# A change to a kernel

A Trainium2 kernel in raw Bass. Each change is traced through the code before it is run; then its result is given, and at the end why.

## The inputs

From the reference program:

~~~python
kernel_name = 'mk_xattn_ffn_d2_seqx_r4_b0ce83'
~~~

The reference program's inputs, by name, type and shape:

~~~text
x: float32 [16, 128, 256]
ctx_768: float32 [16, 128, 192]
L0_xattn_ln1_g: float32 [256]
L0_xattn_ln1_b: float32 [256]
L0_xattn_ln2_g: float32 [192]
L0_xattn_ln2_b: float32 [192]
L0_xattn_Wq: float32 [256, 256]
L0_xattn_bq: float32 [256]
L0_xattn_Wk: float32 [192, 256]
L0_xattn_bk: float32 [256]
L0_xattn_Wv: float32 [192, 256]
L0_xattn_bv: float32 [256]
L0_xattn_Wo: float32 [256, 256]
L0_xattn_bo: float32 [256]
L0_ffn_slot_init: float32 [64, 256]
L0_ffn_slot_scale: float32 [64, 1]
L0_ffn_w1: float32 [128, 512]
L0_ffn_b1: float32 [128]
L0_ffn_w2: float32 [64, 128]
L0_ffn_b2: float32 [64]
L0_ffn_gru_wih: float32 [768, 256]
L0_ffn_gru_whh: float32 [768, 256]
L0_ffn_gru_bih: float32 [768]
L0_ffn_gru_bhh: float32 [768]
L0_ffn_wv: float32 [256, 256]
L0_ffn_bv: float32 [256]
L0_ffn_wo: float32 [256, 256]
L0_ffn_bo: float32 [256]
L0_ffn_tau: float32 [1]
L1_xattn_Wq: float32 [256, 256]
L1_xattn_bq: float32 [256]
L1_xattn_Wk: float32 [192, 256]
L1_xattn_bk: float32 [256]
L1_xattn_Wv: float32 [192, 256]
L1_xattn_bv: float32 [256]
L1_xattn_W1: float32 [256, 512]
L1_xattn_b1: float32 [512]
L1_xattn_W2: float32 [512, 256]
L1_xattn_b2: float32 [256]
L1_ffn_gate_w: float32 [8, 256]
L1_ffn_w13_weight: float32 [8, 1024, 256]
L1_ffn_w2_weight: float32 [8, 256, 512]
~~~

## The kernel

This version passes the check below. Parts that the changes do not touch are left out, as marked.

~~~python
from contextlib import ExitStack
import numpy as np
import concourse.bass as bass
from concourse import mybir
F32 = mybir.dt.float32
ALU = mybir.AluOpType
ACT = mybir.ActivationFunctionType
AXX = mybir.AxisListType.X
P = 128
B, S, D = 16, 128, 256
DC = 192
KD = D // P
GB = 4
GT = GB * S
NG = B // GB
# ... lines 16 to 50 left out
def build(nc, x_d, ctx_d, ctxT_d, keep_d, fold_d, rows_d, w13_d, w2_d, xh_d, out_d):
    with ExitStack() as stack:
        def sb(name, shape, dt=F32):
            return stack.enter_context(nc.sbuf_tensor(name, shape, dt))
# ... lines 55 to 77 left out
        def row(name):
            at, n = ROWS[name]
            return rows[:, at:at + n]
        assert FOLD_N <= 6 * 1024
        ident, ones = kept("ident"), kept("ones")
        qk = sb("qk", [P, KD, D])
        vo = sb("vo", [P, KD, D])
        vo_row = sb("vo_row", [P, D])
        q_col = sb("q_col", [P, KD])
        u_col = sb("u_col", [P, KD])
        w_col = sb("w_col", [P, KD])
        spread = sb("spread", [P, 2 * KD, P])
        slots = sb("slots", [P, KD, NSLOT])
        slot_mean = sb("slot_mean", [P, KD])
        b1_col = sb("b1_col", [P, 1])
        inv_tau = sb("inv_tau", [P, 1])
        ab1_col = sb("ab1_col", [P, H1 // P])
        b_rz = sb("b_rz", [P, 6])
        gh = sb("gh", [P, 6, NSLOT])
        fvo = sb("fvo", [P, KD, D])
        fvo_row = sb("fvo_row", [P, D])
        a, b, c, d, e, f, XT0, X0, XH0 = (carve(1024) for _ in range(9))
        KT, Q1, YT = (carve(1024).rearrange("p (t n) -> p t n", t=KD) for _ in range(3))
        X0, XH0 = (v.rearrange("p (t n) -> p t n", t=GB) for v in (X0, XH0))
        X1, XH3, X4, XH4 = (sb(t, [P, GB, D]) for t in ("X1", "XH3", "X4", "XH4"))
        V1 = sb("V1", [P, GB, 2, D])
        spare_hf = sb("HF", [P, H1 // P * GT])
        spare_ot = sb("OT", [P, KD * GT])
        def split(v, t):
            return v.rearrange("p (t n) -> p t n", t=t)
        HF, OT, xT0 = split(spare_hf[:, :], H1 // P), split(spare_ot[:, :], KD), split(XT0, KD)
        xT1 = sb("xT1", [P, KD, GT])
        C = split(a[:, 0:GB * DC], GB)
        CH, CT, Q, V = split(b, GB), split(c, KD), split(d, KD), split(e, GB)
        PR, PT = split(f[:, 0:512], GB), split(f[:, 512:1024], GB)
        HT = f[:, 0:512]
        LG, LK, EX, MK = (split(a[:, 256 * n:256 * n + 256], GB) for n in range(4))
        AL, RW = split(b[:, 0:256], GB), b[:, 256:512]
        AT = b[:, 512:1024].rearrange("p (h o n) -> p h o n", h=2, o=2)
        GI, NN = split(c[:, 0:512], KD), split(c[:, 512:1024], KD)
        RZ = split(d, 2)
        DF, SN = split(e[:, 0:512], KD), split(e[:, 512:1024], KD)
        SV = split(f[:, 512:1024], 2)
        KB = [split(ring[:, 1024 * n:1024 * n + HT4 * S], HT4) for n in range(2)]
        PP = [split(ring[:, 1024 * n:1024 * n + 1024], HT8) for n in range(2, 4)]
        PQ = [split(ring[:, 1024 * n:1024 * n + 1024], HT8) for n in range(4, 6)]
        norms = ("xh", "ch", "xh2", "xh3", "xh4")
# ... lines 125 to 130 stand in the diff
        sm = sb("sm", [P, GB])
        m8 = sb("m8", [P, GB, 8])
        mx = [sb(f"mx{n}", [P, HT8]) for n in range(2)]
        rc = [sb(f"rc{n}", [P, P]) for n in range(2)]
        gl = sb("gl", [P, B, NE])
        PICKS = NPICK * B
        BF16 = mybir.dt.bfloat16
        hot = ring[:, 0:PICKS * P // 2].bitcast(BF16).rearrange("p (k n) -> p k n", k=PICKS)
        hot_tile = ring[:, PICKS * P // 2:PICKS * P // 2 + PICKS * NT].bitcast(BF16).rearrange("p (k v t) -> p k v t", k=PICKS, v=2)
        cmp1, cmp2 = (V1[:, 2 * h:2 * h + 2, :, :].rearrange("p t o n -> p (t o n)") for h in range(2))
        spare = ([XH3[:, n // 2, n % 2 * P:(n % 2 + 1) * P] for n in range(2 * GB)]
                 + [ring[:, 4864 + P * n:4864 + P * (n + 1)] for n in range(2 * GB)])
        prob, masked, first, second, picked, sums, sums2, total, place, work = (v.rearrange("p (b e) -> p b e", b=B) for v in spare[:10])
        one_hot = ring[:, 4096:4096 + PICKS * NT // 2].bitcast(BF16).rearrange("p (k t) -> p k t", k=PICKS)
        g_top, r4, g_ok = (v[:, 0:B * NGRP].rearrange("p (b g) -> p b g", b=B) for v in spare[10:13])
        cols = spare[13]
        g_max, n_tiles, t_off, t_end, e_flt = cols[:, 0:B], cols[:, B:B + NE], cols[:, 24:32], cols[:, 32:40], cols[:, 40:40 + NT]
        pos = spare[14][:, 0:2 * B].rearrange("p (k b) -> p k b", k=2)
        w_sum = spare[14][:, 2 * B:3 * B]
        col_at, tile_at = (spare[14][:, n * B:(n + 2) * B] for n in (3, 5))
        hole = spare[15][:, NT:2 * NT]
        e_min = spare[15][:, 0:NT]
        at_i = sb("at_i", [P, PICKS], mybir.dt.int32)
        e_id = sb("e_id", [P, NT], mybir.dt.int32)
        blank = sb("blank", [P, ROW])
        tile_hot = sb("tile_hot", [P, NT, NE])
        row_no = sb("row_no", [P, NT], mybir.dt.int32)
        row_w = [sb(f"row_w{u}", [P, 1]) for u in range(DEEP)]
        row_w8 = [sb(f"row_w8{u}", [P, NE]) for u in range(DEEP)]
        at = KEEP["wih"][0]
        assert KEEP["aW2"][0] + KEEP["aW2"][1] - at >= DEEP * ROW + 2 * D + 2 * INTER
        XI = [keep[:, at + ROW * n:at + ROW * (n + 1)] for n in range(DEEP)]
        at += DEEP * ROW
        XIT = [keep[:, at + D * n:at + D * n + D].rearrange("p (k n) -> p k n", k=KD) for n in range(2)]
        at += 2 * D
        HA = [keep[:, at + INTER * n:at + INTER * n + INTER] for n in range(2)]
        YO = [spare_ot[:, D * n:D * n + D] for n in range(DEEP)]
        keep_in, fold_in, rows_in = sem("keep_in"), sem("fold_in"), sem("rows_in")
        keep_in2, fold_in2 = sem("keep_in2"), sem("fold_in2")
        x_in, c_in, y_in, stored = (sem(t) for t in ("x_in", "c_in", "y_in", "stored"))
        names = ("xh xv ch ch_pad xT_ps xT cT_ps cT q_ps q v_ps v s_ps nm p pT_ps pT o_ps "
# ... lines 172 to 178 stand in the diff
        blank_set, hot_ok, placed = sem("blank_set"), sem("hot_ok"), sem("placed")
        tiles_hot, starts_hot = sem("tiles_hot"), sem("starts_hot")
        w2_in, e_known = sem("w2_in"), sem("e_known")
        w13_in = [sem(f"w13_in{u}") for u in range(DEEP)]
        weights_ok, weights_in = sem("weights_ok"), sem("weights_in")
        g_diff, g_exp, picks, counted, routed = (sem(t) for t in ("g_diff", "g_exp", "picks", "counted", "routed"))
        xi_in = [sem(f"xi_in{u}") for u in range(DEEP)]
        xt_ps, xt, g_ps, u_ps, silu, act_ok, y_ps, y_ok, picked_ok, added = (
            sem("e_" + t) for t in ("xt_ps", "xt", "g_ps", "u_ps", "silu", "act_ok", "y_ps", "y_ok", "picked_ok", "added"))
        x_g = x_d.rearrange("(g b) p d -> g p b d", b=GB)
        c_g = ctx_d.rearrange("(g b) p d -> g p b d", b=GB)
        out_g, xh_g = (t.rearrange("(g b) p d -> g p b d", b=GB)
                       for t in (v[0:B * S, 0:D].rearrange("(b p) d -> b p d", b=B) for v in (out_d, xh_d)))
        LAST, UNITS = NG - 1, 2 * GB
        XT_PS, Y_PS = ps[:, 4, 0:D], [ps[:, 5 + u, 0:D] for u in range(2)]
        FIRST = DEEP + 1
        assert (NT - 2 - FIRST) % DEEP == 0
        def tiles_of(eng, step):
            for r in range(FIRST):
                step(0, r)
            with eng.Fori(0, (NT - 2 - FIRST) // DEEP) as m:
                for r in range(FIRST, FIRST + DEEP):
                    step(m, r)
        def bank(k):
            return ps[:, k, :]
        def attend_bank(u):
            return 7 if u < UNITS - 1 else 0
        def halves(k, n=2):
            return ps[:, k:k + n, :].rearrange("p t (h n) -> p (t h) n", h=2)
        block = stack.enter_context(nc.Block())
        @block.sync
        def _(sp):
            def rows_of(m):
                sp.wait_ge(s["al"], m)
                sp.dma_start(C, c_g[m]).then_inc(c_in, 16)
                sp.wait_ge(s["x2"], m)
                sp.dma_start(X0, x_g[m]).then_inc(x_in, 16)
            def context_of(m, first=False):
                if not first:
                    sp.wait_ge(s["v1_ps"], m)
                sp.dma_start(YT, ctxT_d[m]).then_inc(y_in, 16)
            sp.dma_start(X0, x_g[0]).then_inc(x_in, 16)
            sp.dma_start(C, c_g[0]).then_inc(c_in, 16)
            sp.dma_start(keep[:, 0:KEEP_A], keep_d[:, 0:KEEP_A]).then_inc(keep_in, 16)
            sp.dma_start(ring[:, 0:FOLD_A], fold_d[:, 0:FOLD_A]).then_inc(fold_in, 16)
            sp.dma_start(ring[:, FOLD_A:FOLD_N], fold_d[:, FOLD_A:FOLD_N]).then_inc(fold_in2, 16)
            sp.dma_start(rows[:, :], rows_d.partition_broadcast(P)).then_inc(rows_in, 16)
            sp.dma_start(keep[:, KEEP_A:KEEP_N], keep_d[:, KEEP_A:KEEP_N]).then_inc(keep_in2, 16)
            context_of(0, first=True)
            for n in range(NE):
                sp.dma_start(w2e[:, n * W2_N:(n + 1) * W2_N], w2_d[n]).then_inc(w2_in, 16)
            with sp.Fori(0, LAST) as n:
                rows_of(n + 1)
                context_of(n + 1)
            sp.wait_ge(weights_ok, 2)
            sp.dma_start(xh_d[0:B * S, D:ROW].rearrange("(b p) e -> p b e", b=B), prob).then_inc(weights_in, 16)
            sp.wait_ge(e_known, 1)
            for t in range(NT):
                if t >= DEEP:
                    sp.wait_ge(u_ps, t - DEEP + 1)
                e = sp.value_load(e_id[0:1, t:t + 1], min_val=0, max_val=NE - 1)
                sp.dma_start(W13[t % DEEP], w13_d[bass.ds(e, 1), :, :].rearrange("e p n -> (e p) n")).then_inc(w13_in[t % DEEP], 16)
            sp.wait_ge(added, 16 * NT)
        @block.gpsimd
# ... lines 243 to 249 stand in the diff
                root(m, "ch")
            def spread_keys(n, u):
                bb, t = u // 2, u % 2
                if u == 0:
                    pool.wait_ge(s["k"], n + 1)
                if u >= 2:
                    pool.wait_ge(s["sc_ps"], UNITS * n + u - 1)
                pool.tensor_tensor(KB[u % 2], KT[:, t, bb * S:(bb + 1) * S].unsqueeze(1).broadcast_to([P, HT4, S]),
                                   kept("head_mask").unsqueeze(2).broadcast_to([P, HT4, S]), ALU.mult).then_inc(s["kb"], 1)
            def add_value_row(m):
                pool.wait_ge(s["xh"], m + 1)
                pool.tensor_tensor(X0, X0, vo_row[:, :].unsqueeze(1).broadcast_to([P, GB, D]), ALU.add).then_inc(s["xv"], 1)
            def add_bias(n):
                pool.wait_ge(s["xh3"], n + 1)
                pool.tensor_tensor(X1[:, :, :], X1[:, :, :],
                                   row("ab2").unsqueeze(1).broadcast_to([P, GB, D]), ALU.add).then_inc(s["xb"], 1)
            pool.memset(minus_half[:, :], -0.5).then_inc(half_set, 1)
            pool.wait_ge(half_set, 1)
            pool.memset(blank[:, :], 0.0).then_inc(blank_set, 1)
            roots_in(0)
            pool.memset(V1[:, :, :, :], 0.0).then_inc(v1_zero, 1)
            pool.wait_ge(rows_in, 16)
            pool.wait_ge(fold_ok, 4)
            add_value_row(0)
            root(0, "xh2")
            root(0, "xh3")
            with pool.Fori(0, LAST) as n:
                spread_keys(n, 0)
                roots_in(n + 1)
                spread_keys(n, 1)
                spread_keys(n, 2)
                add_value_row(n + 1)
                spread_keys(n, 3)
                spread_keys(n, 4)
                spread_keys(n, 5)
                spread_keys(n, 6)
                root(n + 1, "xh2")
                spread_keys(n, 7)
                add_bias(n)
                root(n, "xh4")
                root(n + 1, "xh3")
            for u in range(UNITS):
                spread_keys(LAST, u)
            add_bias(LAST)
            root(LAST, "xh4")
            pool.wait_ge(tiles_hot, 1)
            for k in range(NPICK):
                of_k = slice(k * B, (k + 1) * B)
                pool.tensor_tensor(hot_tile[:, of_k, 1, :], one_hot[:, of_k, :], kept("tile_start").unsqueeze(2).broadcast_to([P, B, NT]), ALU.mult).then_inc(starts_hot, 1)
            def fetch(t):
                if t >= DEEP:
                    pool.wait_ge(xt_ps, t - DEEP + 1)
                    pool.wait_ge(picked_ok, t - DEEP + 1)
                pool.indirect_dma_start(out=XI[t % DEEP], out_offset=None, in_=xh_d,
                                        in_offset=bass.IndirectOffsetOnAxis(ap=row_no[:, t:t + 1], axis=0)).then_inc(xi_in[t % DEEP], 16)
            def add(t):
                pool.wait_ge(y_ok, t + 1)
                if t:
                    pool.wait_ge(added, 16 * t)
                pool.indirect_dma_start(out=out_d, out_offset=bass.IndirectOffsetOnAxis(ap=row_no[:, t:t + 1], axis=0),
                                        in_=YO[t % DEEP], in_offset=None, compute_op=ALU.add).then_inc(added, 16)
            pool.wait_ge(stored, 32 * (NG + 1))
            pool.wait_ge(weights_in, 16)
            pool.wait_ge(routed, 1)
            for t in range(AHEAD):
                fetch(t)
            for t in range(NT):
                add(t)
                if t + AHEAD < NT:
# ... lines 319 to 328 stand in the diff
            def query(m):
                act.wait_ge(s["q_ps"], m + 1)
                for t in range(KD):
                    ins = act.activation(Q[:, t, :], bank(1 + t), ACT.Identity, bias=q_col[:, t:t + 1], scale=kept("ln2_g")[:, t:t + 1])
                ins.then_inc(s["q"], 1)
            def value(m):
                act.wait_ge(s["v_ps"], m + 1)
                act.copy(V, halves(0)).then_inc(s["v"], 1)
            def exp_scores(m):
                act.wait_ge(s["nm"], m + 1)
                for t in range(GB):
                    ins = act.activation(PR[:, t, :], bank(2)[:, t * S:(t + 1) * S], ACT.Exp, bias=nm[:, t:t + 1],
                                         scale=float(D) ** -0.5, accum_out=sm[:, t:t + 1])
                ins.then_inc(s["p"], 1)
            def probs_turned(m):
# ... lines 344 to 349 stand in the diff
            def hidden(m):
                act.wait_ge(s["h_ps"], m + 1)
                act.activation(HT, bank(1), ACT.Gelu, bias=b1_col[:, 0:1], scale=1.0).then_inc(s["h"], 1)
            def exp_logits(m):
                act.wait_ge(s["top"], m + 1)
                for t in range(GB):
                    ins = act.activation(EX[:, t, :], LG[:, t, :], ACT.Exp, bias=nm[:, t:t + 1], scale=inv_tau[:, 0:1])
                ins.then_inc(s["ex"], 1)
            def shares_turned(m):
                act.wait_ge(s["aT_ps"], m + 1)
                for o in range(2):
                    ins = act.activation(AT[:, :, o, :], bank(0)[:, 0:2 * P].rearrange("p (h n) -> p h n", h=2),
                                         ACT.Copy, scale=kept("half_mask")[:, o:o + 1])
                ins.then_inc(s["aT"], 1)
            def gates(m):
                act.wait_ge(s["rz"], m + 1)
                act.activation(RZ, RZ, ACT.Sigmoid).then_inc(s["rz_act"], 1)
            def candidate(m):
                act.wait_ge(s["n_pre"], m + 1)
                for t in range(KD):
                    ins = act.activation(NN[:, t, :], NN[:, t, :], ACT.Tanh, bias=kept("bih")[:, 4 + t:5 + t], scale=1.0)
                ins.then_inc(s["n_act"], 1)
            def key(n):
                act.wait_ge(s["k_ps"], n + 1)
                for k in range(KD):
# ... lines 375 to 380 stand in the diff
                act.wait_ge(s["v1_ps"], n + 1)
                for o in range(2):
                    half = lambda v: v.rearrange("p t (h n) -> p t h n", n=32)[:, :, :, o * HD:(o + 1) * HD]
                    ins = act.copy(half(V1[:, :, o, :]), half(halves(5)))
                ins.then_inc(s["v1"], 1)
            def query1(n):
                act.wait_ge(s["q1_ps"], n + 1)
                for t in range(KD):
                    ins = act.activation(Q1[:, t, :], bank(3 + t), ACT.Identity, bias=kept("abq")[:, t:t + 1], scale=1.0)
                ins.then_inc(s["q1"], 1)
            def exp1(n, u):
                act.wait_ge(s["sub"], UNITS * n + u + 1)
                act.activation(PP[u % 2], PP[u % 2], ACT.Exp, scale=float(HD) ** -0.5).then_inc(s["exp"], 1)
            def probs1_turned(n, u):
                act.wait_ge(s["pt_ps"], UNITS * n + u + 1)
                if u >= 2:
                    act.wait_ge(s["ot_ps"], UNITS * n + u - 1)
                act.copy(PQ[u % 2], ps[:, 5:7, :].rearrange("p t (h n) -> p (t h) n", h=4)).then_inc(s["pt"], 1)
            def hidden1(n):
                for m in range(H1 // P):
                    act.wait_ge(s["f_ps"], H1 // P * n + m + 1)
# ... lines 402 to 407 stand in the diff
                act.wait_ge(s["gl_ps"], n + 1)
                act.copy(gl[:, bass.ds(n * GB, GB), :], split(bank(7)[:, 0:GB * NE], GB)).then_inc(s["gl"], 1)
            def exp_gate(lo, hi):
                act.wait_ge(g_diff, 1 if hi < B else 2)
                act.activation(prob[:, lo:hi], prob[:, lo:hi], ACT.Exp).then_inc(g_exp, 1)
            def store(n):
                act.wait_ge(s["xh4"], n + 1)
                act.dma_start(out_g[n], X4[:, :, :]).then_inc(stored, 16)
                act.dma_start(xh_g[n], XH4[:, :, :]).then_inc(stored, 16)
            act.wait_ge(keep_in, 16)
            rows_turned(0)
            context_turned(0)
            act.wait_ge(blank_set, 1)
            act.dma_start(out_d[B * S:B * S + P, :], blank[:, 0:D]).then_inc(stored, 16)
            act.dma_start(xh_d[B * S:B * S + P, :], blank[:, :]).then_inc(stored, 16)
            act.wait_ge(v1_zero, 1)
            act.wait_ge(fold_ok, 2)
            query(0)
            exp_scores(0)
            value(0)
            probs_turned(0)
            act.wait_ge(keep_in2, 16)
            key(0)
            rows2_turned(0)
            hidden(0)
            exp_logits(0)
            shares_turned(0)
            gates(0)
            candidate(0)
            rows3_turned(0)
            with act.Fori(0, LAST) as n:
                query1(n)
                rows_turned(n + 1)
                value1(n)
                context_turned(n + 1)
                exp1(n, 0)
                query(n + 1)
                probs1_turned(n, 0)
                exp1(n, 1)
                exp_scores(n + 1)
                probs1_turned(n, 1)
                value(n + 1)
                probs_turned(n + 1)
                for u in (2, 3, 4):
                    exp1(n, u)
                    probs1_turned(n, u)
                rows2_turned(n + 1)
# ... lines 455 to 471 left out
            query1(LAST)
            value1(LAST)
            for u in range(UNITS):
                exp1(LAST, u)
                probs1_turned(LAST, u)
            exp_gate(0, B - GB)
            hidden1(LAST)
            rows4_turned(LAST)
            gate_logits(LAST)
            store(LAST)
# ... lines 482 to 488 left out
            def answer(m, r):
# ... lines 490 to 493 left out
                act.activation(YO[r % DEEP], Y_PS[r % 2], ACT.Copy, scale=row_w[r % DEEP][:, 0:1]).then_inc(y_ok, 1)
# ... lines 495 to 508 left out
        def _(pe):
# ... lines 510 to 515 left out
            def turn_rows(src, banks):
                for k, o in enumerate(banks):
                    for t in range(GB):
                        ins = turn(bank(o)[:, t * S:(t + 1) * S], src[:, t, k * P:(k + 1) * P])
                return ins
            def turn_x(m):
                pe.wait_ge(s["xh"], m + 1)
                turn_rows(XH0, (0, 1)).then_inc(s["xT_ps"], 1)
            def turn_context(m):
                pe.wait_ge(s["xT"], m + 1)
                pe.wait_ge(s["ch"], m + 1)
                pe.wait_ge(s["ch_pad"], m + 1)
                turn_rows(CH, (2, 7)).then_inc(s["cT_ps"], 1)
# ... lines 529 to 557 left out
            def turn_x2(m):
                pe.wait_ge(s["xh2"], m + 1)
                turn_rows(XH0, (2, 0)).then_inc(s["xT2_ps"], 1)
# ... lines 561 to 568 left out
            def slot_inputs(m):
# ... lines 570 to 574 left out
                for k in range(KD):
                    for t in range(GB):
                        at = (k * GB + t) * NSLOT
                        ins = mm(bank(1)[:, at:at + NSLOT], [(XH0[:, t, k * P:(k + 1) * P], AL[:, t, :])])
# ... lines 579 to 603 left out
            def turn_x3(n):
                pe.wait_ge(s["xh3"], n + 1)
                turn_rows(XH3, (1, 2)).then_inc(s["xT3_ps"], 1)
# ... lines 607 to 659 left out
            def turn_x4(n):
                pe.wait_ge(s["xh4"], n + 1)
                turn_rows(XH4, (3, 4)).then_inc(s["xT4_ps"], 1)
# ... lines 663 to 717 left out
            with pe.Fori(0, LAST) as n:
# ... lines 719 to 765 left out
            query1(LAST)
            score1(LAST, 0, 3, 2)
            for u in range(UNITS):
                if u + 1 < UNITS:
                    score1(LAST, u + 1, 0 if u % 2 == 0 else 3, 2)
                turn_probs1(LAST, u)
                if u:
                    attend1(LAST, u - 1)
            attend1(LAST, UNITS - 1)
            hidden1(LAST)
            outputs1(LAST, 0)
            outputs1(LAST, 1)
            turn_x4(LAST)
            gate_logits(LAST)
# ... lines 780 to 789 left out
            pe.wait_ge(w2_in, 16 * NE)
            pe.wait_ge(routed, 1)
            def turn_in(m, r):
                pe.wait_ge(xi_in[r % DEEP], 16 * (m + r // DEEP + 1))
                if r:
                    pe.wait_ge(xt, DEEP * m + r)
                for k in range(KD):
                    ins = turn(XT_PS[:, k * P:(k + 1) * P], XI[r % DEEP][:, k * P:(k + 1) * P])
                ins.then_inc(xt_ps, 1)
            def gate_up(m, r):
                t = DEEP * m + r
                pe.wait_ge(xt, t + 1)
                pe.wait_ge(w13_in[r % DEEP], 16 * (m + r // DEEP + 1))
                for g, done in enumerate((g_ps, u_ps)):
                    for i in range(INTER // P):
                        at = [(2 * k + g) * INTER + i * P for k in range(KD)]
                        ins = mm(ps[:, 2 * (r % 2) + g, i * P:(i + 1) * P], [(W13[r % DEEP][:, at[k]:at[k] + P], XIT[r % 2][:, k, :]) for k in range(KD)])
                    ins.then_inc(done, 1)
            def down(m, r):
                t = DEEP * m + r
                at = pe.value_load(e_id[0:1, bass.ds(t, 1)], min_val=0, max_val=NE - 1) * W2_N
                pe.wait_ge(act_ok, t + 1)
                if r >= 2:
                    pe.wait_ge(y_ok, t - 1)
                for k in range(INTER // P):
                    ins = pe.matmul(Y_PS[r % 2], HA[r % 2][:, k * P:(k + 1) * P], w2e[:, bass.ds(at + k * D, D)],
                                    start=(k == 0), stop=(k == INTER // P - 1))
                ins.then_inc(y_ps, 1)
            def step(m, r):
                turn_in(m, r + 2)
                gate_up(m, r + 1)
                down(m, r)
            turn_in(0, 0)
            turn_in(0, 1)
            gate_up(0, 0)
            tiles_of(pe, step)
            gate_up(0, NT - 1)
            down(0, NT - 2)
            down(0, NT - 1)
        @block.vector
        def _(dve):
            settle = dve.drain
            def spread_of(src, width, name, scale=1.0, eps=EPS):
                for t in range(GB):
                    dve.bn_stats(stat[name][:, t, :], src[:, t, 0:width])
                gather_stats(name, scale, eps)
            def gather_stats(name, scale=1.0, eps=EPS):
                settle()
# ... lines 838 to 857 stand in the diff
                settle()
                dve.tensor_scalar(nm[:, :], nm[:, :], -float(D) ** -0.5, None, ALU.mult).then_inc(s["nm"], 1)
            def over_sum(m):
                dve.wait_ge(s["p"], m + 1)
                dve.reciprocal(sm[:, :], sm[:, :])
                settle()
            def add_attention(m):
                dve.wait_ge(s["xv"], m + 1)
                for half in range(2):
                    dve.wait_ge(s["o_ps"], 2 * m + half + 1)
                    own = range(GB)[GB // 2 * half:GB // 2 * (half + 1)]
                    for t in own:
                        dve.scalar_tensor_tensor(X0[:, t, :], halves(0)[:, t, :], sm[:, t:t + 1], X0[:, t, :], ALU.mult, ALU.add)
                    settle()
                    for t in own:
                        dve.bn_stats(stat["xh2"][:, t, :], X0[:, t, :])
            def top(m):
                dve.wait_ge(s["lg_ps"], m + 1)
                dve.tensor_tensor(LG, split(bank(2)[:, 0:GB * NSLOT], GB), row("b2").unsqueeze(1).broadcast_to([P, GB, NSLOT]), ALU.add)
                settle()
                for t in range(GB):
                    dve.max(m8[:, t, :], LG[:, t, :])
                settle()
                for t in range(GB):
                    dve.match_replace(LK[:, t, :], m8[:, t, :], LG[:, t, :], NEG)
                dve.tensor_scalar(nm[:, :], m8[:, :, 0], inv_tau[:, 0:1], -1.0, ALU.mult, ALU.mult).then_inc(s["top"], 1)
                settle()
                dve.tensor_tensor(MK, LK, LG, ALU.is_lt)
            def shares(m):
                settle()
                dve.wait_ge(s["ex"], m + 1)
                dve.tensor_tensor(EX, EX, MK, ALU.mult)
                settle()
                dve.tensor_reduce(sm[:, :], EX, AXX, ALU.add)
                settle()
                dve.reciprocal(sm[:, :], sm[:, :])
                settle()
                dve.tensor_tensor(AL, EX, sm[:, :].unsqueeze(2).broadcast_to([P, GB, NSLOT]), ALU.mult).then_inc(s["al"], 1)
            def slot_inputs(m):
                dve.wait_ge(s["ws_ps"], m + 1)
                dve.tensor_scalar(RW, bank(2)[:, 0:256], 1e-8, None, ALU.add)
                settle()
                dve.reciprocal(RW, RW)
                settle()
                dve.wait_ge(s["si_ps"], m + 1)
                dve.tensor_tensor(GI, split(bank(1), KD), RW.unsqueeze(1).broadcast_to([P, KD, 256]), ALU.mult).then_inc(s["gi"], 1)
            def per_batch(v):
                return v.rearrange("p (t n) -> p t n", t=GB)
# ... lines 906 to 914 left out
            def candidate(m):
                dve.wait_ge(s["rz_act"], m + 1)
                for k in range(KD):
                    dve.tensor_tensor(per_batch(NN[:, k, :]), per_batch(RZ[:, 0, k * 256:(k + 1) * 256]), for_batches(gh[:, 4 + k, :]), ALU.mult)
# ... lines 919 to 921 left out
            def new_slots(m):
                dve.wait_ge(s["n_act"], m + 1)
                for k in range(KD):
                    dve.tensor_tensor(per_batch(DF[:, k, :]), for_batches(slots[:, k, :]), per_batch(NN[:, k, :]), ALU.subtract)
                settle()
                dve.tensor_tensor(DF, DF, split(RZ[:, 1, :], KD), ALU.mult)
# ... lines 928 to 932 left out
            def add_slots(m):
                for half in range(2):
                    own = slice(GB // 2 * half, GB // 2 * (half + 1))
                    dve.wait_ge(s["fo_ps"], 2 * m + half + 1)
                    ins = dve.tensor_tensor(X1[:, own, :], X0[:, own, :], halves(1 + half, 1), ALU.add)
                    settle()
                    for t in range(GB)[own]:
                        dve.bn_stats(stat["xh3"][:, t, :], X1[:, t, :])
                ins.then_inc(s["x2"], 1)
            def shift(n, u, at=3):
# ... lines 943 to 948 left out
                dve.tensor_tensor(PP[u % 2], sc, mx[u % 2][:, :].unsqueeze(2).broadcast_to([P, HT8, S]), ALU.subtract).then_inc(s["sub"], 1)
            def divide(n, u):
# ... lines 951 to 955 left out
                dve.tensor_tensor(OT[:, t, bb * S:(bb + 1) * S], bank(o)[:, 0:S], rc[u % 2][:, :], ALU.mult).then_inc(s["ot"], 1)
            def add_outputs(n, half):
# ... lines 958 to 962 left out
                dve.tensor_tensor(X4[:, own, :], X1[:, own, :], halves(3 + half, 1), ALU.add)
                settle()
                for t in range(GB)[own]:
                    dve.bn_stats(stat["xh4"][:, t, :], X4[:, t, :])
            def route(lo, hi):
# ... lines 968 to 970 left out
                def ranks(v, n, before, out):
# ... lines 972 to 976 left out
                    dve.tensor_tensor(two_, two_, kept(before, n).unsqueeze(1).broadcast_to([P, n_b, n, n]), ALU.mult)
# ... lines 978 to 985 left out
                dve.tensor_tensor(part(prob), part(gl), over(g_max), ALU.subtract).then_inc(g_diff, 1)
# ... lines 987 to 991 left out
                dve.tensor_tensor(part(prob), part(prob), over(g_max), ALU.mult)
# ... lines 993 to 998 left out
                dve.tensor_tensor(in_groups(masked), in_groups(prob), part(g_ok).unsqueeze(3).broadcast_to([P, n_b, NGRP, NE // NGRP]), ALU.mult)
# ... lines 1000 to 1005 left out
                dve.tensor_tensor(part(prob), part(masked), part(picked), ALU.mult)
                settle()
                dve.tensor_reduce(part(w_sum), part(prob), AXX, ALU.add)
                settle()
                dve.reciprocal(part(w_sum), part(w_sum))
                settle()
                dve.tensor_tensor(part(prob), part(prob), over(w_sum), ALU.mult).then_inc(weights_ok, 1)
            norm_in(0)
            def folded():
                settle()
                dve.tensor_copy(mark[:, :], kept("bq")[:, 0:1]).then_inc(fold_ok, 1)
            dve.wait_ge(keep_in, 16)
            dve.wait_ge(fold_ps, 1)
            dve.tensor_tensor(u_col[:, :], ps[:, 5, 0:KD], kept("bq"), ALU.add)
            for m in range(KD):
                dve.tensor_scalar(qk[:, m, :], ps[:, 3, m * D:(m + 1) * D], kept("ln1_g")[:, m:m + 1], None, ALU.mult)
            folded()
            dve.wait_ge(fold_ps, 2)
            dve.tensor_tensor(q_col[:, :], ps[:, 7, 0:KD], kept("ln2_g"), ALU.mult)
            folded()
            dve.wait_ge(fold_ps, 3)
            dve.tensor_tensor(w_col[:, :], ps[:, 0, 0:KD], kept("bv"), ALU.add)
            for m in range(KD):
                dve.tensor_scalar(vo[:, m, :], ps[:, 4, m * D:(m + 1) * D], kept("ln2_g")[:, m:m + 1], None, ALU.mult)
            settle()
            for k in range(KD):
                dve.tensor_scalar(spread[:, k, :], ones, w_col[:, k:k + 1], None, ALU.mult)
                dve.tensor_scalar(spread[:, 2 + k, :], ones, kept("fbv")[:, k:k + 1], None, ALU.mult)
            folded()
            dve.wait_ge(rows_in, 16)
            dve.tensor_tensor(slots[:, :, :], fold("slots"), row("slot_scale").unsqueeze(1).broadcast_to([P, KD, NSLOT]), ALU.mult)
            dve.tensor_scalar(inv_tau[:, :], row("tau"), -1.0, None, ALU.mult)
            dve.tensor_copy(b_rz[:, :], kept("bhh"))
            most(0)
            dve.tensor_tensor(inv_tau[:, :], inv_tau[:, :], row("tau"), ALU.max)
            dve.tensor_reduce(slot_mean[:, :], slots[:, :, :], AXX, ALU.add)
            dve.tensor_tensor(b_rz[:, 0:4], b_rz[:, 0:4], kept("bih")[:, 0:4], ALU.add)
            settle()
            dve.tensor_scalar(inv_tau[:, :], inv_tau[:, :], 0.1, None, ALU.add)
            dve.tensor_scalar(slot_mean[:, :], slot_mean[:, :], 1.0 / NSLOT, None, ALU.mult)
            settle()
            dve.reciprocal(inv_tau[:, :], inv_tau[:, :])
            dve.wait_ge(fold_ps, 4)
            dve.tensor_tensor(vo_row[:, :], ps[:, 5, 0:D], row("bo"), ALU.add)
            dve.tensor_copy(fvo[:, :, :], split(ps[:, 6, :], KD))
            folded()
            over_sum(0)
            dve.wait_ge(fold_ps, 5)
            dve.tensor_tensor(b1_col[:, :], ps[:, 6, 0:1], kept("b1"), ALU.add)
            dve.tensor_tensor(fvo_row[:, :], ps[:, 3, 0:D], row("fbo"), ALU.add)
# ... lines 1056 to 1062 stand in the diff
            dve.tensor_tensor(gh[:, :, :], ps[:, 4, 0:6 * NSLOT].rearrange("p (m n) -> p m n", m=6),
                              b_rz[:, :].unsqueeze(2).broadcast_to([P, 6, NSLOT]), ALU.add)
            slot_inputs(0)
            gates(0)
            candidate(0)
            new_slots(0)
# ... lines 1069 to 1075 stand in the diff
                norm_in(n + 1)
                shift(n, 0)
                shift(n, 1)
                most(n + 1)
                shift(n, 2)
                divide(n, 0)
                over_sum(n + 1)
                shift(n, 3)
                add_attention(n + 1)
# ... lines 1085 to 1091 stand in the diff
                shift(n, 6)
                divide(n, 4)
                shift(n, 7)
                top(n + 1)
                divide(n, 5)
                divide(n, 6)
                divide(n, 7)
                shares(n + 1)
                slot_inputs(n + 1)
                gates(n + 1)
                candidate(n + 1)
                new_slots(n + 1)
                add_outputs(n, 0)
                add_outputs(n, 1)
                slot_values(n + 1)
# ... lines 1107 to 1114 stand in the diff
                    divide(LAST, u - 2)
            divide(LAST, UNITS - 2)
            divide(LAST, UNITS - 1)
            route(0, B - GB)
# ... lines 1119 to 1125 stand in the diff
            settle()
            here, there, step = total, sums, 1
            while step < B:
                dve.tensor_copy(there[:, 0:step, :], here[:, 0:step, :])
                dve.tensor_tensor(there[:, step:B, :], here[:, step:B, :], here[:, 0:B - step, :], ALU.add)
                settle()
                here, there, step = there, (sums2 if there is sums else sums), 2 * step
            c816 = cmp1[:, 0:NE * B].rearrange("p (e t) -> p e t", e=NE)
            dve.tensor_tensor(c816, here[:, B - 1, :].unsqueeze(2).broadcast_to([P, NE, B]),
                              kept("tile_start").unsqueeze(1).broadcast_to([P, NE, B]), ALU.is_gt)
            settle()
            dve.tensor_reduce(n_tiles, c816, AXX, ALU.add)
            settle()
            c88 = cmp1[:, 0:NE * NE].rearrange("p (e o) -> p e o", e=NE)
            dve.tensor_tensor(c88, kept("before_expert", NE), n_tiles.unsqueeze(1).broadcast_to([P, NE, NE]), ALU.mult)
            settle()
            dve.tensor_reduce(t_off, c88, AXX, ALU.add)
            settle()
            dve.tensor_tensor(t_end, t_off, n_tiles, ALU.add)
            dve.tensor_scalar(t_off, t_off, float(P), None, ALU.mult)
            settle()
            ct8 = cmp1[:, 0:NT * NE].rearrange("p (t e) -> p t e", t=NT)
            dve.tensor_tensor(ct8, t_end.unsqueeze(1).broadcast_to([P, NT, NE]), kept("tile_no").unsqueeze(2).broadcast_to([P, NT, NE]), ALU.is_le)
            dve.tensor_tensor(place, here, total, ALU.subtract)
            settle()
            dve.tensor_reduce(e_flt, ct8, AXX, ALU.add)
            dve.tensor_tensor(place, place, ps[:, 0, 0:B * NE].rearrange("p (b e) -> p b e", b=B), ALU.add)
            settle()
            dve.tensor_scalar(e_id[:, :], e_flt, float(NE - 1), None, ALU.min).then_inc(e_known, 1)
            dve.tensor_scalar(e_min, e_flt, float(NE - 1), None, ALU.min)
            dve.tensor_tensor(place, place, t_off.unsqueeze(1).broadcast_to([P, B, NE]), ALU.add)
            settle()
            for k, which in enumerate((first, second)):
                dve.tensor_tensor(work, place, which, ALU.mult)
                settle()
                dve.tensor_reduce(pos[:, k, :], work, AXX, ALU.add)
                settle()
            at = pos.rearrange("p k b -> p (k b)")
            dve.tensor_copy(at_i[:, :], at)
            settle()
            dve.tensor_scalar(at_i[:, :], at_i[:, :], P - 1, None, ALU.bitwise_and)
            settle()
            dve.tensor_copy(col_at, at_i[:, :])
            settle()
            dve.tensor_tensor(tile_at, at, col_at, ALU.subtract)
            settle()
            dve.tensor_tensor(one_hot, kept("tile_first").unsqueeze(1).broadcast_to([P, PICKS, NT]),
                              tile_at.unsqueeze(2).broadcast_to([P, PICKS, NT]), ALU.is_equal)
            settle()
            dve.tensor_scalar(hot_tile[:, :, 0, :], one_hot, kept("row_next"), None, ALU.mult).then_inc(tiles_hot, 1)
# ... lines 1176 to 1181 left out
            dve.tensor_scalar(hole, ps[:, 2, 0:NT], 0.0, kept("hole_row"), ALU.is_equal, ALU.mult)
# ... lines 1183 to 1187 left out
            dve.tensor_copy(mark[:, :], w_sum[:, 0:1]).then_inc(routed, 1)
            def pick(m, r):
                t, u = DEEP * m + r, r % DEEP
                dve.wait_ge(xi_in[u], 16 * (m + r // DEEP + 1))
                dve.tensor_tensor(row_w8[u][:, :], tile_hot[:, bass.ds(t, 1), :].rearrange("p t e -> p (t e)"), XI[u][:, D:ROW], ALU.mult)
                settle()
                dve.tensor_reduce(row_w[u][:, :], row_w8[u][:, :], AXX, ALU.add).then_inc(picked_ok, 1)
            def gated(m, r):
                dve.wait_ge(silu, DEEP * m + r + 1)
                dve.wait_ge(u_ps, DEEP * m + r + 1)
                dve.tensor_tensor(HA[r % 2], HA[r % 2], ps[:, 2 * (r % 2) + 1, :], ALU.mult).then_inc(act_ok, 1)
# ... lines 1199 to 1206 left out
def packed(parts, width, arrays):
    out = np.zeros((P, width), np.float32)
# ... lines 1209 to 1220 left out
def kernel(**inputs):
# ... lines 1222 to 1258 left out
    ctxT = tiles(ctx.reshape(B * S, DC).T).reshape(P, KD, NG, GT).transpose(2, 0, 1, 3)
# ... lines 1260 to 1274 left out
~~~

## The check

Each version is built for the chip and then run in the instruction-level simulator with its race detector on. The run must end, and the outputs must be finite and agree with the reference within bounds. A version can fail by a data race, a semaphore race, a deadlock, NaN or inf, wrong values, a read of memory that it has not written, or a refusal by the build. The simulator fills memory that was never written with NaN and refuses most reads of bytes that still belong to an earlier tile.

## Change 1, to the kernel above

~~~diff
--- before.py
+++ after.py
@@ -125,6 +125,7 @@
         stat = {m: sb(f"stat_{m}", [P, GB, 6]) for m in norms}
         mv = {m: sb(f"mv_{m}", [P, GB, 2]) for m in norms}
         var = {m: sb(f"var_{m}", [P, GB]) for m in norms}
+        off = {m: sb(f"off_{m}", [P, GB]) for m in norms}
         minus_half = sb("minus_half", [P, GB])
         mark = sb("mark", [P, 1])
         nm = sb("nm", [P, GB])
@@ -172,7 +173,7 @@
                  "xh2 xT2_ps xT2 h_ps h lg_ps top ex al aT_ps aT ws_ps si_ps gi gx_ps rz rz_act n_pre n_act sn sv_ps sv fo_ps x2 "
                  "xh3 xb xT3_ps xT3 k_ps k v1_ps v1 q1_ps q1 f_ps f y_ps xh4 xT4_ps xT4 gl_ps gl "
                  "kb sc_ps sub exp pt_ps pt ot_ps ot")
-        names += "".join(f" var_{m} rs_{m}" for m in norms)
+        names += "".join(f" var_{m} rt_{m} rs_{m}" for m in norms)
         s = {n: sem("s_" + n) for n in names.split()}
         fold_ps, fold_ok = sem("fold_ps"), sem("fold_ok")
         v1_zero, half_set = sem("v1_zero"), sem("half_set")
@@ -243,7 +244,9 @@
         def _(pool):
             def root(n, name):
                 pool.wait_ge(s["var_" + name], n + 1)
-                pool.tensor_tensor(var[name][:, :], var[name][:, :], minus_half[:, :], ALU.pow).then_inc(s["rs_" + name], 1)
+                pool.tensor_tensor(var[name][:, :], var[name][:, :], minus_half[:, :], ALU.pow).then_inc(s["rt_" + name], 1)
+                pool.wait_ge(s["rt_" + name], n + 1)
+                pool.tensor_tensor(off[name][:, :], off[name][:, :], var[name][:, :], ALU.mult).then_inc(s["rs_" + name], 1)
             def roots_in(m):
                 root(m, "xh")
                 pool.memset(CH[:, :, DC:D], 0.0).then_inc(s["ch_pad"], 1)
@@ -319,10 +322,17 @@
                     fetch(t + AHEAD)
         @block.scalar
         def _(act):
+            def norm(n, src, out, width, name):
+                act.wait_ge(s["rs_" + name], n + 1)
+                for t in range(GB):
+                    ins = act.activation(out[:, t, 0:width], src[:, t, 0:width], ACT.Identity, bias=off[name][:, t:t + 1], scale=var[name][:, t:t + 1])
+                ins.then_inc(s[name], 1)
             def rows_turned(m):
+                norm(m, X0, XH0, D, "xh")
                 act.wait_ge(s["xT_ps"], m + 1)
                 act.copy(xT0, ps[:, 0:2, :]).then_inc(s["xT"], 1)
             def context_turned(m):
+                norm(m, C, CH, DC, "ch")
                 act.wait_ge(s["cT_ps"], m + 1)
                 act.copy(CT[:, 0, :], bank(2))
                 act.copy(CT[:, 1, :], bank(7)).then_inc(s["cT"], 1)
@@ -344,6 +354,7 @@
                 act.wait_ge(s["pT_ps"], m + 1)
                 act.copy(PT, split(bank(2), GB)).then_inc(s["pT"], 1)
             def rows2_turned(m):
+                norm(m, X0, XH0, D, "xh2")
                 act.wait_ge(s["xT2_ps"], m + 1)
                 act.copy(xT0[:, 0, :], bank(2))
                 act.copy(xT0[:, 1, :], bank(0)).then_inc(s["xT2"], 1)
@@ -375,6 +386,7 @@
                     ins = act.activation(KT[:, k, :], bank(5 + k), ACT.Identity, bias=kept("abk")[:, k:k + 1], scale=1.0)
                 ins.then_inc(s["k"], 1)
             def rows3_turned(n):
+                norm(n, X1, XH3, D, "xh3")
                 act.wait_ge(s["xT3_ps"], n + 1)
                 act.copy(xT0, ps[:, 1:3, :]).then_inc(s["xT3"], 1)
             def value1(n):
@@ -402,6 +414,7 @@
                     ins = act.activation(HF[:, m, :], bank(3 + m), ACT.Relu, bias=ab1_col[:, m:m + 1], scale=1.0)
                 ins.then_inc(s["f"], 1)
             def rows4_turned(n):
+                norm(n, X4, XH4, D, "xh4")
                 act.wait_ge(s["xT4_ps"], n + 1)
                 act.copy(xT1[:, :, :], ps[:, 3:5, :]).then_inc(s["xT4"], 1)
             def gate_logits(n):
@@ -838,20 +851,15 @@
                 for t in range(GB):
                     dve.bn_aggr(mv[name][:, t, :], stat[name][:, t, :])
                 settle()
-                dve.tensor_scalar(var[name][:, :], mv[name][:, :, 1], scale, eps, ALU.mult, ALU.add).then_inc(s["var_" + name], 1)
-            def norm(n, src, out, width, name):
-                dve.wait_ge(s["rs_" + name], n + 1)
-                for t in range(GB):
-                    ins = dve.tensor_scalar(out[:, t, 0:width], src[:, t, 0:width], mv[name][:, t, 0:1], var[name][:, t:t + 1],
-                                            ALU.subtract, ALU.mult)
-                ins.then_inc(s[name], 1)
+                dve.tensor_scalar(off[name][:, :], mv[name][:, :, 0], -1.0, None, ALU.mult)
+                dve.tensor_scalar(var[name][:, :], mv[name][:, :, 1], scale, eps, ALU.mult, ALU.add)
+                settle()
+                dve.tensor_copy(mark[:, :], minus_half[:, 0:1]).then_inc(s["var_" + name], 1)
             def norm_in(m):
                 dve.wait_ge(x_in, 16 * (m + 1))
                 spread_of(X0, D, "xh", 1.0 + EPS, EPS * EPS)
-                norm(m, X0, XH0, D, "xh")
                 dve.wait_ge(c_in, 16 * (m + 1))
                 spread_of(C, DC, "ch")
-                norm(m, C, CH, DC, "ch")
             def most(m):
                 dve.wait_ge(s["s_ps"], m + 1)
                 dve.tensor_reduce(nm[:, :], split(bank(2), GB), AXX, ALU.max)
@@ -1056,7 +1064,6 @@
             folded()
             add_attention(0)
             gather_stats("xh2")
-            norm(0, X0, XH0, D, "xh2")
             top(0)
             shares(0)
             dve.wait_ge(fold_ps, 6)
@@ -1069,7 +1076,6 @@
             slot_values(0)
             add_slots(0)
             gather_stats("xh3")
-            norm(0, X1, XH3, D, "xh3")
             dve.wait_ge(fold_ps, 7)
             dve.tensor_tensor(ab1_col[:, :], ps[:, 7, 0:H1 // P], kept("ab1"), ALU.add)
             with dve.Fori(0, LAST) as n:
@@ -1085,7 +1091,6 @@
                 divide(n, 1)
                 gather_stats("xh2")
                 shift(n, 4)
-                norm(n + 1, X0, XH0, D, "xh2")
                 divide(n, 2)
                 shift(n, 5)
                 divide(n, 3)
@@ -1107,8 +1112,6 @@
                 gather_stats("xh4")
                 add_slots(n + 1)
                 gather_stats("xh3")
-                norm(n, X4, XH4, D, "xh4")
-                norm(n + 1, X1, XH3, D, "xh3")
             for u in range(UNITS):
                 shift(LAST, u, 0 if u % 2 else 3)
                 if u >= 2:
@@ -1119,7 +1122,6 @@
             add_outputs(LAST, 0)
             add_outputs(LAST, 1)
             gather_stats("xh4")
-            norm(LAST, X4, XH4, D, "xh4")
             route(B - GB, B)
             dve.wait_ge(counted, 1)
             dve.tensor_copy(total, ps[:, 1, 0:B * NE].rearrange("p (b e) -> p b e", b=B))
~~~

### Trace

1. The hunks, in order.
 - `off` is added: five new SBUF tiles `[P, GB]`, 16 bytes per partition each.
 - Five new semaphores `rt_*` are added to `names`.
 - Pool `root` now increments `rt_`, waits on it, multiplies `off` by `var` in place, then increments `rs_`.
 - ACT gains `norm`, called at the start of `rows_turned`, `context_turned`, `rows2_turned`, `rows3_turned` and `rows4_turned`. It reads X0, C, X1, X4, `off`, `var` and writes XH0, CH, XH3, XH4.
 - DVE `gather_stats` writes `off` = -mean and `var`, drains, then copies `minus_half[:, 0:1]` to `mark` with the `var_` increment.
 - DVE `norm` and all its calls, in `norm_in` and in the main program, go.

2. Arithmetic. DVE gives off = -mean and var = scale·v + eps. Pool makes var = var^-0.5, then off = -mean·rstd. ACT computes `func(scale * in + bias)` with Identity, that is rstd·x - mean·rstd. This equals the old subtract-then-multiply up to rounding. The `[P, 1]` bias and scale operands are legal on ACT, as `query` already uses both forms. Values are right.

3. Semaphore counts in Pool. On trip m, `root` waits `var_xh >= m+1`, increments `rt_xh` to m+1, waits for m+1, then increments `rs_xh` to m+1. For xh4, `root(n, "xh4")` runs n = 0..LAST-1 in the loop and LAST after it, giving 1..NG. Each semaphore has one incrementing site, in order on one engine. No second source can meet the wait. The pow-to-multiply read of `var` is covered by the `rt_` wait.

4. Does Pool's multiply see DVE's `off`? The `var_` increment sits on the `mark` copy, after `settle()`, a drain. The PSUM page of the Trainium skill says that drain waits for the engine to go fully idle. So both `off` and `var` are complete before the increment.

5. X0 under ACT's norm. Pool's `add_value_row` waits `s["xh"] >= m+1`, now raised by ACT's last activation, and then writes X0. `add_bias` likewise waits `xh3` before it changes X1. ACT's read of DMA data in X0 is ordered through DVE's `x_in` wait, `var_xh`, and Pool's `rs_xh`. The read of C follows the same path by `c_in` and `rs_ch`. These close.

6. CH is `b`, shared with AL, RW and AT; XH0 was read by PE's `slot_inputs`. When ACT writes for m+1, `rs_ch >= m+2` follows DVE's `norm_in(m+1)`. In DVE's program that comes after `slot_inputs(m)`, which waited `si_ps`, and after `new_slots(m)`, which waited `n_act`. So AL and XH0 reads by PE are behind it by the `si_ps` wait. The pad columns 192:256 of CH are written by Pool, ACT writes 0:192, so the two do not overlap. Closed on the printed lines.

7. The new read in `gather_stats`: `dve.tensor_copy(mark[:, :], minus_half[:, 0:1])`. Who writes `minus_half`? Only Pool: `pool.memset(minus_half[:, :], -0.5).then_inc(half_set, 1)`, followed by `pool.wait_ge(half_set, 1)`, a wait on Pool alone. Which wait holds DVE back at its first use? DVE's program begins with `norm_in(0)`. It waits `x_in >= 16`, runs four `bn_stats` on X0, drains, runs `bn_aggr`, drains, writes `off` and `var`, drains, and copies.

8. Is there a transitive order through `x_in`? The SP line is `sp.dma_start(X0, x_g[0]).then_inc(x_in, 16)`, the first instruction on SP, with no wait ahead of it. Nothing from Pool reaches it. The second use, for "ch", waits only `c_in`, from the second SP DMA, likewise unwaited. The waits that would chain from Pool come later, `s_ps` in `most(0)` among them. The old DVE code never read `minus_half` on the printed lines, and its `norm` waited `rs_xh`, which came from Pool; that wait is removed and would in any case come after this read. No printed DVE line waits `half_set`.

9. Would timing hide it? Pool's memset is its first instruction on a `[P, 4]` tile, while DVE waits for a DMA whose fixed cost the Trainium skill puts at about 2 µs. The bytes are therefore very likely already written, and the copied value is thrown away into `mark`, so no NaN spreads. A race detector that goes by ordering still has a Pool write and a DVE read of the same bytes with no semaphore path between them.

10. `mark` itself is written by DVE only, on the printed lines, and no printed line reads its value. Each of the repeated writes to `mark` stands behind a `settle()`, a drain. This is harmless.

11. Deadlock at ACT's new waits. `rows2_turned(n+1)` stands after `probs1_turned(n, 4)` and waits `rs_xh2`. Pool's `root(n+1, "xh2")` stands after `spread_keys(n, 6)`, which needs `sc_ps >= 8n+5`, the scores of units 0..4. Those units' exps are ahead of the ACT wait. DVE's `gather_stats("xh2")` stands after `divide(n, 1)` and needs `xv` and `o_ps` of n+1, whose ACT work also precedes. At the start, the new wait in `rows_turned(0)` needs only `rs_xh`, raised early by Pool. No cycle appears; PE's loop body is left out.

12. Reuse of `off` and `var` for the next trip. For xh, DVE rewrites them after the chain from `xh` through `si_ps`. For xh4, the lines of `add_outputs` that wait before writing X4 are left out, so that point is left open.

13. Weighing. Values, counts and progress hold on the printed lines. The fault is DVE's first read of `minus_half`, unordered with Pool's memset on every schedule and met at the first `gather_stats`. The forecast is a data race report on that tile; a never-written read is only the less likely timing variant.

Verdict before the run: it fails with a data race (chance of passing: 6 in 100).

### Result

The version failed with a data race.

~~~text
RaceCondition: Single-core race (core 0)
READ(minus_half) without proper synchronization with prior op WRITE(minus_half) which is Pool instruction #5, but this READ is only synchronized with Pool instructions through #4.
Prior Instruction I-678 :  PL Memset out=[dt.float32@minus_half_set:[[4, 128], [1, 4]]] mode=Const constant=3204448256  update:S[half_set]++1
Current Instruction I-3366 : DVE TensorCopy out=[dt.float32@mark_set:[[1, 128], [1, 1]]] in=[dt.float32@minus_half_set:[[4, 128], [1, 1]]]  update:S[s_var_xh]++1
~~~

## Trying a fix

Steps 7 to 9 found this fault. The DVE TensorCopy I-3366, which raises `s_var_xh`, reads `minus_half` while ordered only through Pool #4; memset I-678 is Pool #5. The copy needs a settled source that DVE itself wrote: `off[name]`. No other printed DVE line reads `minus_half`.

~~~diff
--- before.py
+++ after.py
@@ -855,5 +855,5 @@
                 dve.tensor_scalar(var[name][:, :], mv[name][:, :, 1], scale, eps, ALU.mult, ALU.add)
                 settle()
-                dve.tensor_copy(mark[:, :], minus_half[:, 0:1]).then_inc(s["var_" + name], 1)
+                dve.tensor_copy(mark[:, :], off[name][:, 0:1]).then_inc(s["var_" + name], 1)
             def norm_in(m):
                 dve.wait_ge(x_in, 16 * (m + 1))
~~~

DVE writes `off[name]` before `settle()`, so the copy reads complete bytes of its own engine. Pool overwrites `off` only after `var_`, which this copy raises, so that side is ordered too. Counts and space stay as they were. The remaining risk is what the race hid: ACT's moved `norm` may stand behind a wait that the left-out PE order makes circular, or the left-out waits around X4 may fall short. A pass is more likely. Chance of passing: 77 in 100.

The patched version passed the check.

The patched version passed, so the pass confirms that the first read of `minus_half` was the fault, and the feared circular wait in the left-out PE order did not show; it was not run on a chip. The patch cures the fault for the check: DVE now copies bytes that it wrote and drained itself. It gives up nothing of the change: the drain, the copy to `mark` and the `var_` count stay. A DVE wait on `half_set` ahead of `norm_in(0)` would be another place to mend; no run tested it.

## Why change 1 failed

The rule comes from the message: a read on one engine needs a semaphore path from the write on another. Before the change no printed DVE line read `minus_half`, and Pool's `pow` read it behind Pool's own wait.

The architecture page of the Trainium skill calls unsynced concurrent access to the same memory a real hazard. Here the copied value only goes to `mark`, and no printed line uses it, so a chip's outputs would likely not change (not run).

On a chip. Only the checker objects to this; by the code and the pages no harm to the result on a chip follows (not run).

The trace in hindsight. The forecast was right. Steps 7 and 8 decided it, and they hold: they found the sole printed wait on `half_set` on Pool and followed `x_in` back to an SP DMA that nothing holds. Step 9's view that timing would hide the missing order is an estimate, and the result does not test it for a chip. Steps 11 and 12 rested partly on left-out lines: PE's loop body, and the waits of `add_outputs`. The patched version passed with the same `off` tiles, `rt_` waits and ACT `norm`, so both doubts close for the simulator.

To carry over. When a change adds a read of a tile that another engine writes, even a dummy read of a constant tile that only carries a semaphore increment, check that the reading engine has a wait leading back to that write. A wait on the writing engine alone orders nothing for another engine, unless an increment that follows it reaches a wait on the reader ahead of the read.
